# Macaron block: half feed-forward, causal latent attention, half feed-forward

A Trainium2 kernel in raw Bass, and a series of changes to it. Each change is traced through the code, then its result is given.

Every engine runs its own program over rounds `t` from -2 to `B`: a round prepares batch `t + 2`, takes the score maxima of batch `t + 1`, attends on batch `t` and finishes batch `t - 1`. In the finishing part DVE inverts the row sums of `den_bank` into `den_inv`, spreads them over `y_norm` with `stream_shuffle`, and Pool's `scale_y` multiplies in `y_sb`. The projection of `y_norm` lands in `aux`, DVE's `add_tail` adds `x1_back`, and the sync queue stores the finished tile; `x1` itself is parked in the output tensor between rounds. The last round has no attention, and `closing` and `close_y` do the scaling instead. Counting semaphores order everything: `wait_batch(eng, sem, t, off, per, k)` waits for `(t + off) * per + k`.

## The inputs

The reference program's inputs, by name, type and shape:

~~~text
L0_attn_x_bld: float32 [16, 512, 128]
L0_attn_Wq: float32 [128, 16, 64]
L0_attn_Wkv_down: float32 [128, 32]
L0_attn_Wk_up: float32 [32, 16, 64]
L0_attn_Wv_up: float32 [32, 16, 64]
L0_attn_Wout: float32 [16, 64, 128]
L0_ffn_kernel: float32 [128, 128]
L0_ffn_bias: float32 [128]
L0_ffn_a: float32 [128, 16]
L0_ffn_b: float32 [16, 128]
~~~

## The kernel

This version passes the check below. Parts that the changes do not touch are left out, as marked.

~~~python
from contextlib import ExitStack
import concourse.bass as bass
from concourse import mybir
F32 = mybir.dt.float32
F32R = mybir.dt.float32r
ALU = mybir.AluOpType
ACT = mybir.ActivationFunctionType
AX = mybir.AxisListType
P = 128
B, L, D = 16, 512, 128
H, HD, LD = 16, 64, 32
RANK = 16
TT = L // P
HG = P // LD
G = H // HG
EPS = 1e-5
QMAX = 7.0
ROUND = 1.5 * 2.0 ** 23
KS = 3 * LD
TRIO = 3
HALF_TILE = P // 2
SUB = L // HALF_TILE
MASK_ROWS = -(-HALF_TILE // TRIO)
STEP_BITS = 52
CLEAR_BITS = 20
KC = KS + MASK_ROWS
KM = KC + 1
REGION = 8
STRIPS = REGION * (TT - 1) + 2 * TT + 2
HIDDEN = [(REGION + 2) * j + 3 for j in range(TT)]
SEEN = [slice(REGION * j + 2 * (1 - half), (REGION + 2) * j + 3 - half) for j in range(TT) for half in range(2)]
OWN = [slice((REGION + 2) * j + 2, (REGION + 2) * j + 4) if half == 0 else slice(REGION * j, REGION * j + 2)
       for j in range(TT) for half in range(2)]
LATER = [slice(REGION * (TT - 1) + 2 * j + 2, REGION * (TT - 1) + 2 * j + 4) for j in range(TT - 1)]
PLACES = [(0, REGION, 0, 2, 2, TT), (2, REGION + 2, 0, 2, 1, TT), (REGION + 2, REGION, 0, 0, 2, TT - 1),
          (2 * REGION + 4, REGION, 2, 0, 2, TT - 2), (3 * REGION + 6, REGION, 4, 0, 2, TT - 3)]
MASK_CHAIN = TRIO + 2 + 2 + TRIO + 1 + 2 + 1
MASK_STEPS = MASK_CHAIN + 2 * 4
F_UNITS = 8
HALF = H // 2
LATS = 3
RING = 3
PAIRS = HALF // 2
MAX_ROWS = PAIRS * SUB
HALF_UNITS = ([unit for p in (0, 2) for unit in (
    [(p, 7)], [(p, 6), (p, 0)], [(p, 5), (p, 1)], [(p, 4), (p, 2)],
    [(p + 1, 7)], [(p + 1, 6), (p + 1, 0)], [(p + 1, 5), (p + 1, 1)], [(p + 1, 4), (p + 1, 2)], [(p, 3), (p + 1, 3)])])
PAIR_UNITS = len(HALF_UNITS) // 2
A_UNITS = 2 * len(HALF_UNITS) + 2
def max_order(delay):
    return ([(0, u) for u in HALF_UNITS] + [(1, u) for u in HALF_UNITS[:delay]] + [(0, None)]
            + [(1, u) for u in HALF_UNITS[delay:]] + [(1, None)])
MAX_ORDER, FIRST_MAX_ORDER = max_order(4), max_order(1)
def order_of(b):
    return FIRST_MAX_ORDER if b == 0 else MAX_ORDER
def turn_of(b, half):
    return order_of(b).index((half, None))
def last_of(b, half):
    return max(v for v, (of, unit) in enumerate(order_of(b)) if of == half and unit)
KEYS_UNIT, QUERY_UNIT = 3, 4
T_UNITS = 3
EARLY_MASKS = 2
STEPS = G * TT
PARTS_OF = [[None, (0, 1), (1, 1), (2, 1), (3, 1)], [None, (0, 2), (2, 2)], [None, (0, 4)], [None]]
BANKS = [(g, j, part) for g in range(G) for j, parts in enumerate(PARTS_OF) for part in parts]
SCORES = len(BANKS)
GROUP_SCORES = SCORES // G
DMA = 16
Q_DMAS = 3 * HG // 2
def wait_batch(eng, sem, t, off, per, k):
    if t * per + off * per + k > 0:
        eng.wait_ge(sem, t * per + off * per + k)
def nth(par):
    return DMA // 2, DMA - DMA // 2 * par
def scores_by(s):
    return max(u for u, (g, j, part) in enumerate(BANKS) if g * TT + j == s) + 1
MAX_AT = [
    8, 8, 8, 11, 11, 11, 13, 14, 15, 15, 17, 19, 19, 20, 21, 23, 23, 25, 25, 29, 29, 31, 33, 33, 33, 35, 36, 37,
    37, 39, 40, 41, 41, 42, 44, 45, 45, 48]
FIRST_MAX_AT = [
    6, 6, 6, 6, 6, 6, 9, 9, 10, 11, 11, 11, 14, 15, 17, 21, 21, 21, 24, 24, 25, 28, 31, 31, 31, 32, 32, 35, 35,
    39, 40, 40, 40, 43, 45, 45, 47, 51]
FRONT_AT = [2, 4, 11, 15, 19, 30, 31, 37]
PROJECT_AT = [23, 25, 27, 28]
TAIL_AT = [35, 43]
WEIGH_AT = [[9, 9, 13, 13], [17, 21, 21, 21], [31, 31, 33, 33], [47, 47, 50, 50]]
ONES_AT = [21, 39, 50, 50]
LAST_WEIGH_AT = [[8, 12, 15, 15], [20, 21, 21, 21], [32, 39, 39, 39], [50, 61, 62, 65]]
LAST_ONES_AT = [39, 45, 60, 81]
assert all(a <= b for at in (MAX_AT, FIRST_MAX_AT) for a, b in zip(at, [*at[1:], MAX_AT[0] + SCORES]))
MASK_AT = [32, 33, 36, 38]
FRONT_ACT_AT = [3, 0, 13, 16, 20, 30, 32, 39]
NORM_AT = [9, 9, 9, 9]
TAIL_ACT_AT = 36
READ_AT = [15, 28, 37, 49]
SUM_AT = 6
STATS_AT = 6
LOW_AT = [14, 16, 21, 30, 32, 40]
TAIL_SUM_AT = 28
TAIL_STATS_AT = 31
OUT_AT = 43
NEXT_STATS_AT = 23
TURN_AT = 16
INVERT_AT = 7
SPREAD_AT = [8, 10, 14, 19]
SCALE_AT = [10, 10, 14, 17]
ADD_AT = [[8, 10, 11], [19, 21, 21], [22, 34, 37], [39, 45, 49]]
FIRST_RSTD_AT = 38
RSTD_AT = 6
TAIL_RSTD_AT = 35
BIAS_AT = 1
TAIL_BIAS_AT = 34
OPENING_FRONT_AT = [1, 3, 9, 14, 20, 22, 30, 37]
OPENING_FRONT_ACT_AT = [10, 43, 20, 24, 28, 29, 35, 38]
OPENING_NORM_AT = [11, 11, 11, 18]
OPENING_SUM_AT = 2
OPENING_STATS_AT = 5
OPENING_LOW_AT = [15, 29, 32, 35, 40, 41]
OPENING_TURN_AT = 25
VALUES_AT = 37
OPENING_NEXT_STATS_AT = 17
OPENING_FIRST_RSTD_AT = 36
OPENING_RSTD_AT = 14
OPENING_BIAS_AT = 7
LAST_ADD_AT = [[5, 23, 24], [27, 33, 33], [36, 41, 42], [42, 48, 85]]
AWAKE = 2
WARM = [6, 1, 2, 1]
BUSY = [1, 6, 0, 1]
WIDE_FROM = GROUP_SCORES
GROUP_ADDS = TT - 1
POOL_GROUPS = 2
def max_at(b):
    return FIRST_MAX_AT if b == 0 else MAX_AT
def weigh_at(b, g, j):
    return (LAST_WEIGH_AT if b == B - 1 else WEIGH_AT)[g][j]
def ones_at(b, g):
    return (LAST_ONES_AT if b == B - 1 else ONES_AT)[g]
def direct_sums(b, g):
    return b == B - 1 and g == G - 1
def add_at(b, g, j):
    return (LAST_ADD_AT if b == B - 1 else ADD_AT)[g][j - 1]
def macaron_block(nc, x, wq, wkv_down, wk_up, wv_up, wout, ffn_w, ffn_bias, ffn_a, ffn_b, out):
    ctx = ExitStack()
    with ctx:
        def sb(name, shape, dt=F32):
            return ctx.enter_context(nc.sbuf_tensor(name, shape, dt))
        def sem(name):
            return ctx.enter_context(nc.semaphore(name))
        x_tiles = x.rearrange("b (i p) d -> b p i d", p=P)
        out_tiles = out.rearrange("b (i p) d -> b p i d", p=P)
        y_sb = sb("y_sb", [P, G, L])
        y_norm = sb("y_norm", [P, G, L])
        wq_in = y_norm[:, 0:2].rearrange("p g l -> p (g l)")
        wout_in = y_norm[:, 2:4].rearrange("p g (e o) -> p (g e) o", o=D)
        wk_in = y_sb[0:LD, 0:2].rearrange("p g l -> p (g l)")
        wv_in = y_sb[0:LD, 2:4].rearrange("p g l -> p (g l)")
        wkv4 = sb("wkv4", [P, HG, LD])
        a_in = sb("a_in", [P, RANK])
        half_bias = sb("half_bias", [P, D])
# ... lines 160 to 200 left out
        first_probs = [sb(f"first_probs{i}", [P, HG, L]) for i in range(2)]
        later_probs = [[sb(f"later_probs{j}_{i}", [P, HG, L - P * j]) for j in range(1, TT)] for i in range(2)]
        totals = [sb(f"totals{i}", [P, HG, L - P]) for i in range(2)]
        ffn_in, b_in = totals[1][:, 0, 0:D], totals[1][0:RANK, 1, 0:D]
        early = later_probs[1][0][:].rearrange("p e q -> p (e q)")
# ... lines 206 to 209 left out
        quant = early[:, H * LD:H * LD + 2 * D].rearrange("p (i d) -> p i d", d=D)
        den_inv = sb("den_inv", [P, P])
        banks = [ctx.enter_context(nc.psum_tensor(f"bank{i}", [P, L], F32)) for i in range(8)]
        early = totals[0][:].rearrange("p e q -> p (e q)")
# ... lines 214 to 219 left out
        def score_bank(t, u):
            if t == B - 1 and u >= WIDE_FROM:
                return wide_scores[(u - WIDE_FROM) % len(wide_scores)]
            return (score0, score1)[u % 2]
        def out_tile(t, i):
            if t == B:
                return (*ring, aux)[i][:, 0:D]
            return aux[:, i * D:(i + 1) * D]
        ffn_loaded = sem("ffn_loaded")
        bias_loaded = sem("bias_loaded")
# ... lines 230 to 251 left out
        x1_saved = [sem("x1_saved0"), sem("x1_saved1")]
        x1_loaded = sem("x1_loaded")
        q_stacked = [[sem(f"q_stacked{half}{pair}") for pair in range(2)] for half in range(2)]
        keys_landed = sem("keys_landed")
# ... lines 256 to 258 left out
        max_made = sem("max_made")
        mask_made = sem("mask_made")
        mask_kept = sem("mask_kept")
        max_landed = [sem("max_landed0"), sem("max_landed1")]
        s_full = sem("s_full")
        exp_done = sem("exp_done")
        pv_done = sem("pv_done")
        added = sem("added")
        den_done = sem("den_done")
        y_free = sem("y_free")
        den_free = sem("den_free")
        den_made = sem("den_made")
        y_normed = sem("y_normed")
        y_closed = sem("y_closed")
        out_full = sem("out_full")
        x2_closed = sem("x2_closed")
        t_dve = sem("t_dve")
        t_moments = sem("t_moments")
        t_pool = sem("t_pool")
        t_rstd_made = sem("t_rstd_made")
        x2b_made = sem("x2b_made")
        x2b_begun = sem("x2b_begun")
        half_out = sem("half_out")
        t_full = sem("t_full")
        t_free = sem("t_free")
        out_stored = sem("out_stored")
        waits_passed = sem("waits_passed")
        def wait_batch_alone(eng, sem, t, off, per, k):
            wait_batch(eng, sem, t, off, per, k)
            eng.sem_inc(waits_passed, 1)
        def probs_of(g, j):
            return later_probs[g % 2][j - 1] if j else first_probs[g % 2]
        def max_bank(t, v):
            return ring[(t * A_UNITS + v) % RING]
        def stages(t):
            return [0 <= t + off < B for off in (0, 1, 2, -1)]
        def is_first(t):
            return t == -2
        def low_by_pool(t):
            return t == -1
        def front_bank(t, u):
            own = (score0, score1, y_bank, den_bank)
            return own[u - QUERY_UNIT] if is_first(t) and QUERY_UNIT <= u < QUERY_UNIT + G else aux
        def rounds(eng, one_round):
            for t in range(-2, B + 1):
                one_round(t, t % 2)
        def strips(par, rows, of):
            return keys[par][0:rows, of, :].rearrange("r s k -> r (s k)")
        def every(strip_tile, first, step, at_once, count):
            at = strip_tile[:, first:first + at_once, :]
            return bass.AP(at.tensor, at.offset, [at.ap[0], [step * HALF_TILE, count], [1, at_once * HALF_TILE]])
        def stack_head(eng, par, half, e, parts=range(3)):
            for part in parts:
                src = (q_high, q_high, q_low)[part]
                dst = q_stack[par][part * LD:(part + 1) * LD, half * PAIRS + e].rearrange("c w o q -> c (w o q)")
                eng.dma_start(dst.bitcast(F32), src[e * LD:(e + 1) * LD, half].rearrange("c w o q -> c (w o q)").bitcast(F32)
                              ).then_inc(q_stacked[half][e // 2], DMA)
        def place_keys(eng, par):
            staged = keys_staged[:].rearrange("c (b k) -> c b k", k=HALF_TILE).bitcast(F32)
            for to, step, of, of_step, at_once, count in PLACES:
                eng.dma_start(every(keys[par][0:KS].bitcast(F32), to, step, at_once, count),
                              every(staged, of, of_step, at_once, count)).then_inc(keys_landed, DMA)
        block = ctx.enter_context(nc.Block())
        @block.sync
        def _(sp):
            sp.dma_start(ffn_in, ffn_w).then_inc(ffn_loaded, DMA)
            sp.dma_start(x_in[:, 0], x_tiles[0]).then_inc(x_loaded[0], DMA)
            bias = ffn_bias.rearrange("(o f) -> o f", o=1).broadcast_to([P, D])
            sp.dma_start(half_bias[:], bias).then_inc(bias_loaded, DMA)
            sp.dma_start(wkv4[:], wkv_down[:, None, :].broadcast_to([P, HG, LD])).then_inc(wkv_loaded, DMA)
            for dst, src in (
                (wv_in[:], wv_up.rearrange("c h k -> c (h k)")),
                (wout_in[:], wout.rearrange("(g e) k o -> (e k) g o", e=2)),
            ):
                sp.dma_start(dst, src).then_inc(late_loaded, DMA)
            def one_round(t, par):
                attend, top, prep, end = stages(t)
                def place_max(half):
                    wait_batch_alone(sp, a_free, t, 1 - half, A_UNITS, turn_of(t + 1 - half, half) + 1)
                    dst = q_stack[(1 + half + par) % 2][KC:KM, half * PAIRS:(half + 1) * PAIRS]
                    sp.dma_start(dst.rearrange("o p w e q -> o (p w) (e q)").bitcast(F32),
                                 max_t[half][:].bitcast(F32)).then_inc(max_landed[half], DMA)
                if attend:
                    place_max(1)
                if end:
                    wait_batch_alone(sp, x1_saved[1 - par], t, -1, *nth(1 - par))
                    wait_batch_alone(sp, t_free, t, -2, T_UNITS, 1)
                    sp.dma_start(x1_back[:], out_tiles[t - 1]).then_inc(x1_loaded, DMA)
                if t + 3 < B:
                    wait_batch_alone(sp, f_free, t, 1, F_UNITS, 2)
                    sp.dma_start(x_in[:, 1 - par], x_tiles[t + 3]).then_inc(x_loaded[1 - par], DMA)
                if prep:
                    wait_batch_alone(sp, f_free, t, 2, F_UNITS, 2)
                    sp.dma_start(out_tiles[t + 2], x1[:, par]).then_inc(x1_saved[par], DMA)
                def stack_queries(half):
                    wait_batch_alone(sp, f_free, t, 2, F_UNITS, QUERY_UNIT + 2 * (half + 1))
                    wait_batch_alone(sp, s_full, t, 0, SCORES, SCORES // 2 * (half + 1))
                    if low_by_pool(t):
                        sp.wait_ge(low_made, 2 + G // 2 * (half + 1))
                    for e in range(HG):
                        early = is_first(t) and half == 0 and e < PAIRS // 2
                        stack_head(sp, par, half, e, range(2, 3) if early else range(3))
                if top and t < 0:
                    place_max(0)
                if is_first(t):
                    sp.wait_ge(f_free, KEYS_UNIT + 1)
                    place_keys(sp, par)
# ... lines 366 to 369 left out
                if attend and top and t > 0:
                    place_max(0)
                if end:
                    first = 0
                    if not attend:
                        first = TT // 2
                        sp.wait_ge(half_out, 1)
                        sp.dma_start(out_tiles[t - 1][:, 0:first], x2b[:, 0:first]).then_inc(out_stored, DMA)
                    wait_batch_alone(sp, t_free, t, -1, T_UNITS, 3)
                    sp.dma_start(out_tiles[t - 1][:, first:], x2b[:, first:]).then_inc(out_stored, DMA)
                if prep:
                    if not is_first(t):
                        wait_batch_alone(sp, f_free, t, 2, F_UNITS, KEYS_UNIT + 1)
                        wait_batch_alone(sp, s_full, t, 0, SCORES, SCORES)
                        if low_by_pool(t):
                            sp.wait_ge(low_made, 2)
                        place_keys(sp, par)
                    stack_queries(1)
            rounds(sp, one_round)
            sp.wait_ge(out_stored, DMA * (B + 1))
            for saved in x1_saved:
                sp.wait_ge(saved, DMA * B // 2)
        @block.gpsimd
        def _(pool):
            nc.gpsimd.memset(identity[:], 0.0).then_inc(const_made, 1)
            nc.gpsimd.memset(ones[:], 1.0).then_inc(const_made, 1)
            nc.gpsimd.memset(neg_half[:], -0.5).then_inc(const_made, 1)
            nc.gpsimd.memset(row_ones[:], 0.0).then_inc(const_made, 1)
            pool.wait_ge(const_made, 4)
            nc.gpsimd.affine_select(out=identity[:], in_=identity[:], compare_op=ALU.not_equal, fill=1.0, base=0,
                                    pattern=[[-1, P]], channel_multiplier=1).then_inc(const_made, 1)
            pool.wait_ge(const_made, 5)
            nc.gpsimd.tensor_scalar(centering[:], identity[:], -1.0 / D, None, ALU.add).then_inc(const_made, 1)
# ... lines 403 to 443 left out
            def select_rows():
                nc.gpsimd.memset(row_ones[:, G * TT - 1::G * TT], 1.0).then_inc(ones_made, 1)
                pool.wait_ge(ones_made, 1)
            def one_round(t, par):
                attend, top, prep, end = stages(t)
                first_rstd_at = OPENING_FIRST_RSTD_AT if t < 0 else FIRST_RSTD_AT
                rstd_at = OPENING_RSTD_AT if t < 0 else RSTD_AT
                bias_at = OPENING_BIAS_AT if t < 0 else BIAS_AT
                def inverse_deviation(mv, var, rstd, chain, links, done):
                    nc.gpsimd.tensor_scalar(var, mv[:, :, 1], EPS, None, ALU.add).then_inc(chain, 1)
                    pool.wait_ge(chain, links)
                    nc.gpsimd.tensor_tensor(rstd, var, neg_half[:], ALU.pow).then_inc(done, 1)
                def first_rstd(off):
                    wait_batch_alone(pool, f_moments, t, off, 2, 1)
                    wait_batch(pool, f_free, t, off - 1, F_UNITS, 2)
                    inverse_deviation(f_mv[:, 0], f_var[:, 0], f_rstd[:, 0], f_pool, (t + off) * 4 + 1, f_rstd_made)
# ... lines 460 to 463 left out
                    nc.gpsimd.tensor_scalar(f_shift[:, 0], f_mv[:, 1, :, 0], -1.0, None, ALU.mult).then_inc(f_pool, 1)
                    wait_batch(pool, f_pool, t, 2, 4, 3)
                    nc.gpsimd.tensor_tensor(f_rstd[:, 1], f_var[:, 1], neg_half[:], ALU.pow).then_inc(f_pool, 1)
                    wait_batch(pool, f_pool, t, 2, 4, 4)
                    nc.gpsimd.tensor_tensor(f_shift[:, 1], f_shift[:, 0], f_rstd[:, 1], ALU.mult).then_inc(f_rstd_made, 1)
                def tail_rstd():
                    wait_batch_alone(pool, t_moments, t, -1, 1, 1)
                    wait_batch(pool, t_free, t, -2, T_UNITS, 3)
                    inverse_deviation(t_mv[:], t_var[:], t_rstd[:], t_pool, t, t_rstd_made)
                def close_y(i):
                    tile = slice(i * P, (i + 1) * P)
                    wait_batch(pool, y_free, t, -1, G, G)
                    wait_batch(pool, den_made, t, -1, G, i + 1)
                    nc.gpsimd.tensor_tensor(y_norm[:, :, tile], y_sb[:, :, tile], y_norm[:, :, tile],
                                            ALU.mult).then_inc(y_normed, 1)
                def add_probs(off, g, j):
                    wait_batch(pool, exp_done, t, off, SCORES, scores_by(g * TT + j))
                    if j == 1:
                        wait_batch(pool, den_done, t, off, G, g - 1)
                    else:
                        wait_batch(pool, added, t, off, G * GROUP_ADDS, g * GROUP_ADDS + j - 1)
                    total = totals[g % 2][:, :, (j - 1) * P:]
                    nc.gpsimd.tensor_tensor(total, first_probs[g % 2][:, :, P:] if j == 1 else total, probs_of(g, j)[:],
                                            ALU.add).then_inc(added, 1)
                def scale_y(g):
                    wait_batch(pool, den_made, t, -1, G, g + 1)
                    if g == 0:
                        wait_batch(pool, y_free, t, -1, G, G)
                    nc.gpsimd.tensor_tensor(y_norm[:, g, :], y_sb[:, g, :], y_norm[:, g, :], ALU.mult).then_inc(y_normed, 1)
                def take_low(n):
                    pool.wait_ge(f_free, F_UNITS + n + 3)
                    if n > 0:
                        pool.wait_ge(low_made, n)
                    if n == 0:
                        pool.wait_ge(xh_made, 2)
                        nc.gpsimd.tensor_tensor(x_low[:], x_copy, x_high[:].bitcast(F32), ALU.subtract).then_inc(low_made, 1)
                    elif n == 1:
                        pool.wait_ge(kh_made, 2)
                        low = keys_staged[LD:2 * LD, :]
                        nc.gpsimd.tensor_tensor(low, keys_copy, low.bitcast(F32), ALU.subtract).then_inc(low_made, 1)
                    else:
                        g = n - 2
                        pool.wait_ge(qh_made, G + g + 1)
                        nc.gpsimd.tensor_tensor(q_low[:, g // 2, :, g % 2, :], y_sb[:, g].rearrange("p (w q) -> p w q", q=HALF_TILE),
                                                q_high[:, g // 2, :, g % 2, :].bitcast(F32), ALU.subtract).then_inc(low_made, 1)
                def halve_bias():
                    pool.wait_ge(bias_loaded, DMA)
                    nc.gpsimd.tensor_scalar(half_bias[:], half_bias[:], 0.5, None, ALU.mult).then_inc(const_made, 1)
                    pool.wait_ge(const_made, 7)
                def add_bias():
                    wait_batch(pool, f_full, t, 2, F_UNITS, 1)
                    nc.gpsimd.tensor_tensor(x_in[:, par], x_in[:, par], half_bias[:, None, :].broadcast_to([P, TT, D]),
                                            ALU.add).then_inc(xb_made, 1)
# ... lines 517 to 529 left out
                for u in range(SCORES):
                    for n, at in enumerate(OPENING_LOW_AT):
                        if low_by_pool(t) and u == at:
                            take_low(n)
# ... lines 534 to 537 left out
                    for g in range(G):
                        if attend and end and u == SCALE_AT[g]:
                            scale_y(g)
                    if end and not attend and u == SCALE_AT[0]:
                        close_y(0)
                        close_y(2)
                    for off, there in ((-1, end), (0, attend)):
                        for g in range(G):
                            for j in range(1, TT):
                                if there and (t + off < B - 1 or g < POOL_GROUPS) and u - SCORES * off == add_at(t + off, g, j):
                                    add_probs(off, g, j)
                    if prep and u == rstd_at:
                        second_rstd()
                    if end and u == TAIL_RSTD_AT:
                        tail_rstd()
                    if is_first(t) and u == 0:
# ... lines 554 to 572 left out
            def mask_queries(i, g):
                heads = q_stack[i][KS:KC, 2 * g:2 * (g + 1)].rearrange("r p w e q -> r (p w e) q")
                nc.scalar.activation(heads, mask_q[:, None, :].broadcast_to([MASK_ROWS, HG * SUB, HALF_TILE]),
                                     ACT.Copy).then_inc(mask_kept, 1)
            def keep_transposed(half):
                act.wait_ge(w_pe, 4 + half)
                js = slice(half * HG, (half + 1) * HG)
                q_bank, k_bank = (ring[0], ring[2]) if half == 0 else (ring[1], score0)
                nc.scalar.activation(wq_t[:, js, :].rearrange("p j d -> p (j d)"), q_bank[:], ACT.Copy)
                nc.scalar.activation(wk_t[:, js, :].rearrange("p j c -> p (j c)"), k_bank[:, 0:HG * LD],
                                     ACT.Copy).then_inc(w_act, 1)
# ... lines 584 to 602 left out
                def read_y(off, g):
                    wait_batch(act, pv_done, t, off, STEPS, TT * (g + 1))
                    wait_batch(act, y_normed, t, off - 1, G, g + 1)
                    nc.scalar.activation(y_sb[:, g, :], y_bank[:], ACT.Copy).then_inc(y_free, 1)
                def normalise(i):
                    if i == 0:
                        wait_batch(act, f_full, t, 1, F_UNITS, 3)
                        wait_batch(act, f_rstd_made, t, 2, 2, 2)
                    ins = nc.scalar.activation(xn[:, i, :], x1[:, par, i, :], ACT.Identity,
                                               bias=f_shift[:, 1, i:i + 1], scale=f_rstd[:, 1, i:i + 1])
                    ins.then_inc(f_normed, 1)
# ... lines 614 to 643 left out
                def tail_copy():
                    wait_batch(act, t_full, t, -1, T_UNITS, 2)
                    nc.scalar.activation(x2_t[:], aux[:], ACT.Copy).then_inc(t_free, 1)
# ... lines 647 to 667 left out
        def _(pe):
            def warm(n):
                for _ in range(n):
                    nc.tensor.matmul(den_bank[:, 0:P], ones[:], ones[:], start=True, stop=True)
# ... lines 672 to 676 left out
            pe.wait_ge(w_dve, 1)
            nc.tensor.transpose(score1[0:1, 0:P], absmax[:, 0:1], identity[:]).then_inc(w_pe, 1)
            warm(WARM[1])
            pe.wait_ge(w_dve, 2)
            nc.tensor.matmul(score0[:, 0:D], a_t[:], b_in, start=True, stop=True)
            nc.tensor.matmul(score1[:, 0:1], ones[0:1, :], absmax[0:1, 2:3], start=True, stop=True).then_inc(w_pe, 1)
            def centre_weights():
                warm(WARM[2])
                pe.wait_ge(w_dve, 3)
                pe.wait_ge(const_made, 6)
                nc.tensor.matmul(score1[:, 0:D], centering[:], quant[:, 1], start=True, stop=True).then_inc(w_pe, 1)
            def transpose_weights(half):
                pe.wait_ge(w_loaded, 2 * DMA)
# ... lines 690 to 703 left out
            def transpose_values():
                pe.wait_ge(late_loaded, 2 * DMA)
                for j in range(H // 2):
                    last = nc.tensor.transpose(ring[2][:, j * LD:(j + 1) * LD], wv_in[:, j * P:(j + 1) * P],
                                               identity[0:LD, 0:LD])
                last.then_inc(w_pe, 1)
# ... lines 710 to 718 left out
            def one_round(t, par):
# ... lines 720 to 747 left out
                def row_sums(off, g, i, of, start, stop):
                    row = G * TT - 1 - g * TT - i
                    for e in range(HG):
                        last = nc.tensor.matmul(den_bank[e * LD:(e + 1) * LD, 0:P], row_ones[:, row:row + LD],
                                                of[:, e, :], start=start, stop=stop)
                    return last
                def last_sums(g, j):
                    of = probs_of(g, j)
                    for i in range(max(j, 1), TT):
                        last = row_sums(-1, g, i, of[:, :, (i - j) * P:(i - j + 1) * P], start=False, stop=(j == TT - 1))
                    return last
                def weigh_latents(off, g, j):
                    wait_batch(pe, exp_done, t, off, SCORES, scores_by(g * TT + j))
                    if g == 0 and j == 0:
                        wait_batch(pe, lat_turned, t, off, 1, 1)
                        wait_batch(pe, den_free, t, off, 1, 0)
                        if t + off == 0:
                            pe.wait_ge(ones_made, 1)
# ... lines 766 to 784 left out
                def max_unit(off, v):
# ... lines 786 to 793 left out
                    if unit in (HALF_UNITS[0], HALF_UNITS[PAIR_UNITS]):
                        wait_batch(pe, q_stacked[half][HALF_UNITS.index(unit) // PAIR_UNITS], t, off, Q_DMAS * DMA, Q_DMAS * DMA)
                    if v == 0:
                        wait_batch(pe, keys_landed, t, off, len(PLACES) * DMA, len(PLACES) * DMA)
# ... lines 798 to 852 left out
                def keep_awake(n):
                    for _ in range(n):
                        nc.tensor.matmul(score0[:, 0:P], identity[:], identity[:], start=True, stop=True)
                def tail_waits(u):
                    wait_batch(pe, t_free, t, -1, T_UNITS, u)
                    if prep:
                        turns = sum(at < (PROJECT_AT[0], *TAIL_AT)[u] for at in front_at)
                        wait_batch(pe, f_free, t, 2, F_UNITS, turns)
                    elif u == 0:
                        pe.wait_ge(f_free, F_UNITS * B)
                def stay_busy(n):
                    pe.wait_ge(exp_done, B * SCORES)
                    for _ in range(n):
                        nc.tensor.matmul(score1[:, 0:L // 2], identity[:], w_out[:, 0:2, :], start=True, stop=True)
                def stay_busy_by_columns(n):
                    pe.wait_ge(exp_done, B * SCORES)
                    for i in range(n):
                        for e in range(HG):
                            nc.tensor.matmul(score1[e * LD:(e + 1) * LD, 0:L], identity[:, e * LD:(e + 1) * LD],
                                             w_out[:], start=True, stop=True)
# ... lines 873 to 941 left out
        def _(dve):
# ... lines 943 to 945 left out
            def link(ins):
                chain[0] += 1
                ins.then_inc(w_chain, 1)
                dve.wait_ge(w_chain, chain[0])
# ... lines 950 to 981 left out
            def keep_values():
# ... lines 983 to 985 left out
                for odd, o_bank in enumerate(ring[0:2]):
                    for e in (odd, odd + 2):
                        rows = slice(e * LD, (e + 1) * LD)
                        last = nc.vector.tensor_copy(w_out[rows].rearrange("p g o -> p (g o)"), o_bank[rows, :])
                last.then_inc(w_dve, 1)
            def split_keys():
                dve.wait_ge(wkv_loaded, DMA)
                kv = wkv4[:].rearrange("p r c -> p (r c)")
                link(nc.vector.tensor_copy(wkv_high[:], kv))
                nc.vector.tensor_tensor(wkv_low[:], kv, wkv_high[:].bitcast(F32), ALU.subtract).then_inc(w_dve, 1)
            def one_round(t, par):
                attend, top, prep, end = stages(t)
                sum_at = OPENING_SUM_AT if t < 0 else SUM_AT
                stats_at = OPENING_STATS_AT if t < 0 else STATS_AT
                low_at = OPENING_LOW_AT if t < 0 else LOW_AT
                turn_at = OPENING_TURN_AT if is_first(t) else TURN_AT
                next_stats_at = OPENING_NEXT_STATS_AT if t < 0 else NEXT_STATS_AT
                def statistics(src, stats, chain):
                    for i in range(TT):
                        last = nc.vector.bn_stats(stats[:, i, :], src[:, i, :])
                    last.then_inc(chain, 1)
                def moments(stats, mv, chain, per, k, off, done):
                    wait_batch_alone(dve, chain, t, off, per, k)
                    for i in range(TT):
                        last = nc.vector.bn_aggr(mv[:, i, :], stats[:, i, :])
                    last.then_inc(done, 1)
                def max_unit(off, v):
# ... lines 1013 to 1015 left out
                    if unit is None:
                        wait_batch(dve, max_landed[half], t, off, DMA, 0)
                        nc.vector.tensor_scalar(max_t[half][:], bank[0:MAX_ROWS, 0:P], -1.0, None, ALU.mult).then_inc(a_free, 1)
                        return
                    p, w = unit[0]
                    if w == 7:
# ... lines 1022 to 1029 left out
                    if v == last_of(t + off, half):
                        wait_batch(dve, a_free, t, off, A_UNITS, v + 1)
                        for of, first, end, w in ((0, 0, 7, 6), (0, 7, 8, 0), (1, 0, 3, 5), (1, 3, 4, 1), (2, 0, 5, 4), (2, 5, 8, 2)):
                            last = nc.vector.tensor_reduce(maxima[:, half, :, w], strip_max[:, half, of, :, first:end],
                                                           AX.X, ALU.max)
                        last.then_inc(max_made, 1)
                def last_add(off, g, j):
                    wait_batch(dve, exp_done, t, off, SCORES, scores_by(g * TT + j))
                    if j == 1:
                        wait_batch(dve, den_done, t, off, G, g - 1)
                    wait_batch(dve, added, t, off, G * GROUP_ADDS, g * GROUP_ADDS + j - 1)
                    total = totals[g % 2][:, :, (j - 1) * P:]
                    nc.vector.tensor_tensor(total, first_probs[g % 2][:, :, P:] if j == 1 else total, probs_of(g, j)[:],
                                            ALU.add).then_inc(added, 1)
                def next_statistics():
                    wait_batch(dve, x_loaded[1 - par], t, 3, *nth(1 - par))
                    statistics(x_in[:, 1 - par], f_stats[:, 0], f_dve)
                    moments(f_stats[:, 0], f_mv[:, 0], f_dve, 2, 1, 3, f_moments)
                def invert():
                    wait_batch(dve, den_done, t, -1, G, G)
                    nc.vector.reciprocal(den_inv[:], den_bank[:, 0:P]).then_inc(den_free, 1)
                def spread(g):
                    if g == 0:
                        wait_batch_alone(dve, den_free, t, -1, 1, 1)
                    for i in range(TT):
                        last = nc.vector.stream_shuffle(y_norm[:, g, i * P:(i + 1) * P], den_inv[:], [g * TT + i] * LD)
                    last.then_inc(den_made, 1)
                def closing():
                    invert()
                    wait_batch_alone(dve, den_free, t, -1, 1, 1)
                    for i in range(TT):
                        tile = slice(i * P, (i + 1) * P)
                        for g in range(G):
                            last = nc.vector.stream_shuffle(y_norm[:, g, tile], den_inv[:], [g * TT + i] * LD)
                        last.then_inc(den_made, 1)
                        if i % 2:
                            wait_batch(dve, den_made, t, -1, G, i + 1)
                            wait_batch(dve, y_free, t, -1, G, G)
                            nc.vector.tensor_tensor(y_norm[:, :, tile], y_sb[:, :, tile], y_norm[:, :, tile],
                                                    ALU.mult).then_inc(y_closed, 1)
                    wait_batch(dve, x1_loaded, t, -1, DMA, DMA)
                    for i in range(TT - 1):
                        dve.wait_ge(out_full, i + 1)
                        nc.vector.tensor_tensor(x2[:, i, :], out_tile(t, i), x1_back[:, i, :],
                                                ALU.add).then_inc(x2_closed, 1)
                    for i in range(TT - 1):
                        dve.wait_ge(x2_closed, i + 1)
                        nc.vector.bn_stats(t_stats[:, i, :], x2[:, i, :])
                    wait_batch(dve, t_full, t, -1, T_UNITS, 1)
                    nc.vector.tensor_tensor(x2[:, TT - 1, :], out_tile(t, TT - 1), x1_back[:, TT - 1, :],
                                            ALU.add).then_inc(t_free, 1)
                    wait_batch(dve, t_free, t, -1, T_UNITS, 1)
                    nc.vector.bn_stats(t_stats[:, TT - 1, :], x2[:, TT - 1, :]).then_inc(t_dve, 1)
                    moments(t_stats, t_mv, t_dve, 1, 1, -1, t_moments)
# ... lines 1084 to 1093 left out
                def add_tail():
                    wait_batch(dve, t_full, t, -1, T_UNITS, 1)
                    wait_batch(dve, x1_loaded, t, -1, DMA, DMA)
                    nc.vector.tensor_tensor(x2[:].rearrange("p i d -> p (i d)"), aux[:],
                                            x1_back[:].rearrange("p i d -> p (i d)"), ALU.add).then_inc(t_free, 1)
# ... lines 1099 to 1108 left out
                def take_low(n):
                    if n == 0:
                        wait_batch(dve, xh_made, t, 2, 1, 1)
                        nc.vector.tensor_tensor(x_low[:], front_bank(t, 2)[:], x_high[:].bitcast(F32),
                                                ALU.subtract).then_inc(f_free, 1)
                    elif n == 1:
                        wait_batch(dve, kh_made, t, 2, 1, 1)
                        low = keys_staged[LD:2 * LD, :]
                        nc.vector.tensor_tensor(low, front_bank(t, KEYS_UNIT)[LD:2 * LD, :], low.bitcast(F32),
                                                ALU.subtract).then_inc(f_free, 1)
                        if is_first(t):
                            keep_queries(1)
                    else:
                        g = n - 2
                        wait_batch(dve, qh_made, t, 2, G, g + 1)
                        nc.vector.tensor_tensor(q_low[:, g // 2, :, g % 2, :],
                                                front_bank(t, QUERY_UNIT + g)[:].rearrange("p (w q) -> p w q", q=HALF_TILE),
                                                q_high[:, g // 2, :, g % 2, :].bitcast(F32),
                                                ALU.subtract).then_inc(f_free, 1)
                def turn_latents():
# ... lines 1129 to 1131 left out
                    wait_batch(dve, pv_done, t, -1, STEPS, STEPS)
                    for e in range(HG):
                        turned = front_bank(t, KEYS_UNIT)[e * LD:(e + 1) * LD].rearrange("c (i f q) -> c i f q", f=HG, q=LD)
                        last = nc.vector.transpose(lat[(t + 2) % LATS][e * LD:(e + 1) * LD], turned[:, :, e, :])
                    last.then_inc(lat_turned, 1)
                def front_stats():
                    wait_batch(dve, f_free, t, 2, F_UNITS, 2)
                    statistics(x1[:, par], f_stats[:, 1], f_dve)
                    moments(f_stats[:, 1], f_mv[:, 1], f_dve, 2, 2, 2, f_moments)
                def tail_stats():
                    wait_batch(dve, t_free, t, -1, T_UNITS, 1)
                    statistics(x2, t_stats, t_dve)
                    moments(t_stats, t_mv, t_dve, 1, 1, -1, t_moments)
                for u in range(SCORES):
                    if prep and u == sum_at:
                        add_front()
                    if attend and end and u == TAIL_SUM_AT:
                        add_tail()
                    if end and u == OUT_AT:
                        make_out()
                    for n in range(2 + G):
# ... lines 1153 to 1161 left out
                                max_unit(off, v)
                    if prep and u == stats_at:
                        front_stats()
                    if t + 3 < B and u == next_stats_at:
                        next_statistics()
                    if is_first(t) and u == stats_at:
                        split_keys()
                        keep_queries(0)
                    if attend and end and u == TAIL_STATS_AT:
                        tail_stats()
                    if attend and end and u == INVERT_AT:
                        invert()
                    if attend and end and u in SPREAD_AT:
                        spread(SPREAD_AT.index(u))
                    if end and not attend and u == INVERT_AT:
                        closing()
                    for off, there in ((-1, end), (0, attend)):
                        for g in range(G):
                            for j in range(1, TT):
                                if there and t + off == B - 1 and POOL_GROUPS <= g < G - 1 and u - SCORES * off == add_at(t + off, g, j):
                                    last_add(off, g, j)
            rounds(dve, one_round)
_INS = ['L0_attn_x_bld', 'L0_attn_Wq', 'L0_attn_Wkv_down', 'L0_attn_Wk_up', 'L0_attn_Wv_up', 'L0_attn_Wout',
        'L0_ffn_kernel', 'L0_ffn_bias', 'L0_ffn_a', 'L0_ffn_b']
_OUTS = [((16, 512, 128), 'float32')]
def kernel(**inputs):
# ... lines 1188 to 1193 left out
    for name in _INS:
        a = _np.ascontiguousarray(inputs[name])
        arrays[f"in_{name}_dram"] = a
        args.append(nc.dram_tensor(f"in_{name}_dram", a.shape, _mybir.dt.from_np(a.dtype), kind="ExternalInput").ap())
    for i, (shape, dtype) in enumerate(_OUTS):
        dt = _mybir.dt.from_np(_np.dtype(dtype))
        args.append(nc.dram_tensor(f"out_{i}_dram", shape, dt, kind="ExternalOutput").ap())
    macaron_block(nc, *args)
    r = _run(nc, [arrays], core_ids=[0])
    got = tuple(r.results[0][f"out_{i}_dram"] for i in range(len(_OUTS)))
    return got[0]
~~~

## The check

Each version is built for the chip and then run in the instruction-level simulator with its race detector on. The run must end, and the outputs must be finite and agree with the reference within bounds. A version can fail by a data race (a PSUM bank conflict among them), a semaphore race, a deadlock, NaN or inf, wrong values, a read of memory that it has not written, or a refusal by the build. The simulator fills memory that was never written with NaN and refuses most reads of bytes that still belong to an earlier tile.

## Change 1, to the kernel above

~~~diff
--- before.py
+++ after.py
@@ -67,6 +67,7 @@
 GROUP_SCORES = SCORES // G
 DMA = 16
 Q_DMAS = 3 * HG // 2
+SPREAD_GROUPS = 2
 def wait_batch(eng, sem, t, off, per, k):
     if t * per + off * per + k > 0:
         eng.wait_ge(sem, t * per + off * per + k)
@@ -102,7 +103,6 @@
 NEXT_STATS_AT = 23
 TURN_AT = 16
 INVERT_AT = 7
-SPREAD_AT = [8, 10, 14, 19]
 SCALE_AT = [10, 10, 14, 17]
 ADD_AT = [[8, 10, 11], [19, 21, 21], [22, 34, 37], [39, 45, 49]]
 FIRST_RSTD_AT = 38
@@ -268,6 +268,8 @@
         y_free = sem("y_free")
         den_free = sem("den_free")
         den_made = sem("den_made")
+        den_kept = sem("den_kept")
+        den_spread = [sem(f"den_spread{part}") for part in range(G // SPREAD_GROUPS)]
         y_normed = sem("y_normed")
         y_closed = sem("y_closed")
         out_full = sem("out_full")
@@ -318,6 +320,13 @@
             for to, step, of, of_step, at_once, count in PLACES:
                 eng.dma_start(every(keys[par][0:KS].bitcast(F32), to, step, at_once, count),
                               every(staged, of, of_step, at_once, count)).then_inc(keys_landed, DMA)
+        def kept_inverse(b):
+            return out_tiles[b][:, 0, :]
+        def spread_inverse(eng, b, g, groups):
+            rows = kept_inverse(b)[g * TT:(g + groups) * TT]
+            spread = bass.AP(rows.tensor, rows.offset, [[LD * D, HG], [0, LD], [1, groups * L]])
+            eng.dma_start(y_norm[:, g:g + groups].rearrange("c g q -> c (g q)"), spread
+                          ).then_inc(den_spread[g // SPREAD_GROUPS], DMA)
         block = ctx.enter_context(nc.Block())
         @block.sync
         def _(sp):
@@ -350,6 +359,13 @@
                 if prep:
                     wait_batch_alone(sp, f_free, t, 2, F_UNITS, 2)
                     sp.dma_start(out_tiles[t + 2], x1[:, par]).then_inc(x1_saved[par], DMA)
+                if attend and end:
+                    wait_batch_alone(sp, den_free, t, -1, 1, 1)
+                    wait_batch_alone(sp, x1_loaded, t, -1, DMA, DMA)
+                    sp.dma_start(kept_inverse(t - 1), den_inv[:]).then_inc(den_kept, DMA)
+                    wait_batch_alone(sp, den_kept, t, -1, DMA, DMA)
+                    for g in range(0, G, SPREAD_GROUPS):
+                        spread_inverse(sp, t - 1, g, SPREAD_GROUPS)
                 def stack_queries(half):
                     wait_batch_alone(sp, f_free, t, 2, F_UNITS, QUERY_UNIT + 2 * (half + 1))
                     wait_batch_alone(sp, s_full, t, 0, SCORES, SCORES // 2 * (half + 1))
@@ -387,6 +403,7 @@
                     stack_queries(1)
             rounds(sp, one_round)
             sp.wait_ge(out_stored, DMA * (B + 1))
+            sp.wait_ge(den_kept, DMA * (B - 1))
             for saved in x1_saved:
                 sp.wait_ge(saved, DMA * B // 2)
         @block.gpsimd
@@ -473,7 +490,7 @@
                 def close_y(i):
                     tile = slice(i * P, (i + 1) * P)
                     wait_batch(pool, y_free, t, -1, G, G)
-                    wait_batch(pool, den_made, t, -1, G, i + 1)
+                    pool.wait_ge(den_made, i + 1)
                     nc.gpsimd.tensor_tensor(y_norm[:, :, tile], y_sb[:, :, tile], y_norm[:, :, tile],
                                             ALU.mult).then_inc(y_normed, 1)
                 def add_probs(off, g, j):
@@ -486,7 +503,8 @@
                     nc.gpsimd.tensor_tensor(total, first_probs[g % 2][:, :, P:] if j == 1 else total, probs_of(g, j)[:],
                                             ALU.add).then_inc(added, 1)
                 def scale_y(g):
-                    wait_batch(pool, den_made, t, -1, G, g + 1)
+                    if g % SPREAD_GROUPS == 0:
+                        wait_batch(pool, den_spread[g // SPREAD_GROUPS], t, -1, DMA, DMA)
                     if g == 0:
                         wait_batch(pool, y_free, t, -1, G, G)
                     nc.gpsimd.tensor_tensor(y_norm[:, g, :], y_sb[:, g, :], y_norm[:, g, :], ALU.mult).then_inc(y_normed, 1)
@@ -1047,13 +1065,8 @@
                     moments(f_stats[:, 0], f_mv[:, 0], f_dve, 2, 1, 3, f_moments)
                 def invert():
                     wait_batch(dve, den_done, t, -1, G, G)
+                    wait_batch(dve, den_kept, t, -2, DMA, DMA)
                     nc.vector.reciprocal(den_inv[:], den_bank[:, 0:P]).then_inc(den_free, 1)
-                def spread(g):
-                    if g == 0:
-                        wait_batch_alone(dve, den_free, t, -1, 1, 1)
-                    for i in range(TT):
-                        last = nc.vector.stream_shuffle(y_norm[:, g, i * P:(i + 1) * P], den_inv[:], [g * TT + i] * LD)
-                    last.then_inc(den_made, 1)
                 def closing():
                     invert()
                     wait_batch_alone(dve, den_free, t, -1, 1, 1)
@@ -1063,7 +1076,7 @@
                             last = nc.vector.stream_shuffle(y_norm[:, g, tile], den_inv[:], [g * TT + i] * LD)
                         last.then_inc(den_made, 1)
                         if i % 2:
-                            wait_batch(dve, den_made, t, -1, G, i + 1)
+                            dve.wait_ge(den_made, i + 1)
                             wait_batch(dve, y_free, t, -1, G, G)
                             nc.vector.tensor_tensor(y_norm[:, :, tile], y_sb[:, :, tile], y_norm[:, :, tile],
                                                     ALU.mult).then_inc(y_closed, 1)
@@ -1171,8 +1184,6 @@
                         tail_stats()
                     if attend and end and u == INVERT_AT:
                         invert()
-                    if attend and end and u in SPREAD_AT:
-                        spread(SPREAD_AT.index(u))
                     if end and not attend and u == INVERT_AT:
                         closing()
                     for off, there in ((-1, end), (0, attend)):
~~~

The inverse denominators in `den_inv` now reach `y_norm` through DRAM, by a store into `out_tiles` and two broadcast DMAs counted by `den_spread`, instead of the per-round `stream_shuffle` calls. Two things are to be checked: whether the `kept_inverse` rows are used only after `x1_back` has loaded and before the final store of that batch, and whether the DMAs write `y_norm` only after its earlier readers finish.

In round `t` the sync queue issues `sp.dma_start(x1_back[:], out_tiles[t - 1])`. It then waits for `x1_loaded` at `16t`, the total of `t` loads, stores `den_inv` into `kept_inverse(t - 1)`, waits for `den_kept` at `16t` and issues the two broadcasts. `scale_y` waits for its `den_spread` at `16t` before groups 0 and 2. The final store waits for `t_free` at `3t`, and `add_tail` gives its share only after `t_full`, for the projection of the scaled `y_norm`. The rows are therefore read after the load and before the store.

From round 2 on, the earlier readers of `y_norm` are the previous round's `scale_y` and its projection. The sync queue has passed `t_free` at `3(t - 1)` for its previous final store, and that count includes the `add_tail` that waited for that projection. The broadcasts come later in the same queue. In round 1 the earlier readers are the setup's uses of `wq_in` and `wout_in`, which are views of `y_norm`. There the broadcasts wait for the same `den_free` count from `invert` that the first `stream_shuffle` awaited in the kernel above.

`invert` waits for `den_kept` at `16(t - 1)`, so `den_inv` is not rewritten under a store. Only `closing` now raises `den_made`, to 4, and `close_y` waits for 1 and 3.

Verdict: it passes the check.

Result: the version passed the check.

## Change 2, on top of change 1

~~~diff
--- before.py
+++ after.py
@@ -1065,8 +1065,13 @@
                     moments(f_stats[:, 0], f_mv[:, 0], f_dve, 2, 1, 3, f_moments)
                 def invert():
                     wait_batch(dve, den_done, t, -1, G, G)
-                    wait_batch(dve, den_kept, t, -2, DMA, DMA)
                     nc.vector.reciprocal(den_inv[:], den_bank[:, 0:P]).then_inc(den_free, 1)
+                def spread(g):
+                    if g == 0:
+                        wait_batch_alone(dve, den_free, t, -1, 1, 1)
+                    for i in range(TT):
+                        last = nc.vector.stream_shuffle(y_norm[:, g, i * P:(i + 1) * P], den_inv[:], [g * TT + i] * LD)
+                    last.then_inc(den_made, 1)
                 def closing():
                     invert()
                     wait_batch_alone(dve, den_free, t, -1, 1, 1)
~~~

The wait on `den_kept` is removed from `invert`, and the helper `spread` is defined again without a call. Two things are to be checked: whether each `reciprocal` into `den_inv` is still ordered after the previous round's `kept_inverse` store has read it, and whether `den_made` is still incremented only by `closing`, as its absolute waits require.

In round `t - 1` the sync queue stores `den_inv` and waits for `den_kept` at `16(t - 1)` before it issues the broadcasts. Pool's `scale_y` waits for the `den_spread` counts of those broadcasts before it finishes `y_norm`. The projection of that `y_norm` fills `aux`, and DVE's `add_tail` at `TAIL_SUM_AT` waits for it through `t_full` at `3(t - 2) + 1`. `invert` of round `t` stands later in DVE's own in-order queue. The chain store, broadcast, `scale_y`, projection, `add_tail`, `invert` thus puts every `reciprocal` behind the read of `den_inv`. Round 1 has no earlier store, and round 16 follows the `add_tail` of round 15.

`spread` holds a `.then_inc(den_made, 1)`, but the version it starts from has dropped the `u in SPREAD_AT` branch that called it, so the definition issues no instruction. `closing` runs once, in round 16, and raises `den_made` from 0 to 4, one per tile. `close_y` waits for 1 and 3 and `closing` itself for 2 and 4, so each absolute count names the tiles meant.

Verdict: it passes the check.

Result: the version passed the check.

## Change 3, on top of change 1

~~~diff
--- before.py
+++ after.py
@@ -269,7 +269,7 @@
         den_free = sem("den_free")
         den_made = sem("den_made")
         den_kept = sem("den_kept")
-        den_spread = [sem(f"den_spread{part}") for part in range(G // SPREAD_GROUPS)]
+        den_spread = sem("den_spread")
         y_normed = sem("y_normed")
         y_closed = sem("y_closed")
         out_full = sem("out_full")
@@ -325,8 +325,7 @@
         def spread_inverse(eng, b, g, groups):
             rows = kept_inverse(b)[g * TT:(g + groups) * TT]
             spread = bass.AP(rows.tensor, rows.offset, [[LD * D, HG], [0, LD], [1, groups * L]])
-            eng.dma_start(y_norm[:, g:g + groups].rearrange("c g q -> c (g q)"), spread
-                          ).then_inc(den_spread[g // SPREAD_GROUPS], DMA)
+            eng.dma_start(y_norm[:, g:g + groups].rearrange("c g q -> c (g q)"), spread).then_inc(den_spread, DMA)
         block = ctx.enter_context(nc.Block())
         @block.sync
         def _(sp):
@@ -504,7 +503,7 @@
                                             ALU.add).then_inc(added, 1)
                 def scale_y(g):
                     if g % SPREAD_GROUPS == 0:
-                        wait_batch(pool, den_spread[g // SPREAD_GROUPS], t, -1, DMA, DMA)
+                        wait_batch(pool, den_spread, t, -1, G // SPREAD_GROUPS * DMA, (g // SPREAD_GROUPS + 1) * DMA)
                     if g == 0:
                         wait_batch(pool, y_free, t, -1, G, G)
                     nc.gpsimd.tensor_tensor(y_norm[:, g, :], y_sb[:, g, :], y_norm[:, g, :], ALU.mult).then_inc(y_normed, 1)
~~~

The two `den_spread` semaphores become one, which both broadcast DMAs of a round increment and `scale_y` awaits in steps of `DMA`. Two things are to be checked: whether the count that `scale_y` awaits at group 0 implies that the first DMA's half of `y_norm` has landed, and whether the count at group 2 matches the total of both DMAs over all rounds so far.

The sync queue issues both broadcasts of a round one after the other, with no wait between them, and each adds 16 to the same `den_spread`. At group 0 `scale_y` awaits `(t - 1) * 32 + 16`, which is 16 in round 1. A DMA's 16 is a sum of increments from engines that finish independently, and the Trainium skill's page "DMA: Bandwidth & Descriptors" states that with two DMAs in flight on one semaphore an intermediate value does not tell which bytes have landed. Increments from the two broadcasts together can make 16 while part of either one is missing.

At group 2 the awaited count is `(t - 1) * 32 + 32 = 32t`, the full total of both DMAs over `t` rounds, so that wait is exact.

The group 0 wait is met first, in round 1. It can pass on increments of the second DMA, which fills groups 2 and 3, and `scale_y(0)` then multiplies `y_norm[:, 0, :]` before its inverses are there. `scale_y(1)` has no spread wait of its own and inherits the fault. This is a semaphore race that a chip could also show.

Verdict: it fails with a semaphore race.

Result: the version failed with a semaphore race.

~~~text
SemaphoreRace: Pool (I-1340) waits for semaphore $150 den_spread >= 16, which can be met by SP (I-218) (incremented it to 16) and also by SP (I-219) (incremented it to 32): on hardware the wait may pass after either.
~~~

## Change 4, to the kernel above

~~~diff
--- before.py
+++ after.py
@@ -473,7 +473,7 @@
                 def close_y(i):
                     tile = slice(i * P, (i + 1) * P)
                     wait_batch(pool, y_free, t, -1, G, G)
-                    wait_batch(pool, den_made, t, -1, G, i + 1)
+                    pool.wait_ge(den_made, i + 1)
                     nc.gpsimd.tensor_tensor(y_norm[:, :, tile], y_sb[:, :, tile], y_norm[:, :, tile],
                                             ALU.mult).then_inc(y_normed, 1)
                 def add_probs(off, g, j):
~~~

The wait on `den_made` in `close_y` changes from a count relative to the round to the absolute count `i + 1`. Two things are to be checked: whether `den_made` reaching `i + 1` implies that `closing` has written tile `i` of `y_norm`, and whether the `y_free` wait alone leaves every other input of the multiply ordered.

`spread(g)` runs in rounds 1 to 15, where `attend and end` holds, and each call ends in `last.then_inc(den_made, 1)`: 4 per round, 60 before the last round. In round 16 `closing` adds one per tile, so tile `i` of `y_norm` is announced by the count `60 + i + 1`. `close_y(0)` and `close_y(2)` now ask for 1 and 3, counts that the spreads of round 1 had already reached. Both waits pass whatever `closing` has done.

What remains is `wait_batch(pool, y_free, t, -1, G, G)`, a wait for 64. `read_y` raises `y_free` after ACT has copied `y_bank` into `y_sb`, so that input is ordered. `y_norm`, the other input and also the output, is written by DVE's `stream_shuffle` in `closing`, and `y_free` says nothing about those shuffles.

Pool's multiply on `y_norm[:, :, tile]` for tile 0 can therefore run before or during the shuffles that write the same bytes, and no shuffle in `closing` waits for it either. It is a data race on `y_norm`, with the old contents taken for the inverses.

Verdict: it fails with a data race.

Result: the version failed with a data race.

~~~text
RaceCondition: Single-core race (core 0)
WRITE(y_norm) without proper synchronization with prior op WRITE(y_norm) which is Pool instruction #445, but this WRITE is only synchronized with Pool instructions through #444.
Prior Instruction I-2196 :  PL TensorTensor wait:S[den_made]>=1 out=[dt.float32@y_norm_set:[[2048, 128], [512, 4], [1, 128]]] in=[dt.float32@y_sb_set:[[2048, 128], [512, 4], [1, 128]], dt.float32@y_norm_set:[[2048, 128], [512, 4], [1, 128]]] op=AluOpType.mult  update:S[y_normed]++1
Current Instruction I-15077 : DVE StreamShuffle out=[dt.float32@y_norm_set:[[2048, 128], [1, 128]]] in=[dt.float32@den_inv_set:[[128, 128], [1, 128]]] mask=(0, 0, 0, 0, 0, 0, 0, 0, 0, 0, 0, 0, 0, 0, 0, 0, 0, 0, 0, 0, 0, 0, 0, 0, 0, 0, 0, 0, 0, 0, 0, 0) 
~~~
